# A change to a kernel

A Trainium2 kernel in raw Bass. Each change is traced through the code before it is run; then its result is given, and at the end why.

## The inputs

From the reference program:

~~~python
kernel_name = 'mk_vit_tower_postln_d1_tok_img1024_r4_a997c1'
~~~

The reference program's inputs, by name, type and shape:

~~~text
x: float32 [64, 3, 64, 64]
L0_tok_W: float32 [256, 768]
L0_tok_b: float32 [256]
L0_attn_Wq: float32 [256, 256]
L0_attn_Wk: float32 [256, 256]
L0_attn_Wv: float32 [256, 256]
L0_attn_Wo: float32 [256, 256]
L0_attn_lambda_q1: float32 [8]
L0_attn_lambda_k1: float32 [8]
L0_attn_lambda_q2: float32 [8]
L0_attn_lambda_k2: float32 [8]
L0_attn_subln_g: float32 [16]
L0_ffn_w_gate: int32 [768, 256]
L0_ffn_w_up: int32 [768, 256]
L0_ffn_w_down: int32 [256, 768]
~~~

## The kernel

This version passes the check below.

~~~python
from contextlib import ExitStack
import concourse.bass as bass
from concourse import mybir
import math
P = 128
F32 = mybir.dt.float32
F32R = mybir.dt.float32r
I32 = mybir.dt.int32
ALU = mybir.AluOpType
ACT = mybir.ActivationFunctionType
AX_X = mybir.AxisListType.X
DEPTH = 12
LAMBDA_INIT = 0.8 - 0.6 * math.exp(-0.3 * DEPTH)
EPS = 1e-5
WEIGHT_SCALE = 1.0 / 127.0
RSQRT_SEED = float(0x5F3759DF)
def vit_layer(nc, x, tok_w, wqkv, wo, w_gate, w_up, w_down, small, out):
    n_pairs, _, k_tok, pair_tokens = x.shape
    k_model, dim = wqkv.shape[1], wo.shape[2]
    k_hidden = w_down.shape[1] // dim
    hd = dim // 32
    vd = 2 * hd
    groups = 2 * n_pairs
    pairs8 = P // vd
    seq = P // pairs8
    images = P // seq
    tokens = groups * P
    chunk = 2 * P
    chunks = tokens // chunk
    tiles = chunk // P
    heads = dim // vd
    score_scale = float(hd) ** -0.5
    assert pairs8 == 8 and seq == 16 and k_model == 2 and dim == 256 and k_tok == k_hidden
    with ExitStack() as ctx:
        def sb(name, shape, dt=F32):
            return ctx.enter_context(nc.sbuf_tensor(name, shape, dt))
        def sem(name):
            return ctx.enter_context(nc.semaphore(name))
        small_sb = sb("small_sb", [P, small.shape[1]])
        part, at = {}, 0
        for name, width in small_parts(hd):
            part[name] = small_sb[:, at:at + width]
            at += width
        cos_sb, sin_sb, qmask, imask = part["cos"], part["sin"], part["query_mask"], part["image_mask"]
        ident, gain, tok_b = part["identity"], part["gain"], part["tok_b"]
        lam_in = part["lambdas"].rearrange("p (a d) -> p a d", a=4)
        gain_sb = sb("gain_sb", [P, 1])
        lam_prod = sb("lam_prod", [P, 2, hd])
        lam_sum = sb("lam_sum", [P, 2])
        lam_exp = sb("lam_exp", [P, 2])
        neg_lam = sb("neg_lam", [P, 1])
        ident_r = sb("ident_r", [P, P], F32R)
        ones = sb("ones", [P, 1])
        raw = [sb(f"raw{n}", [P, 1536]) for n in range(3)]
        tok_w_f = raw[0][:, :].rearrange("p (k m) -> p k m", k=k_tok)
        wqkv_f = raw[1][:, :].rearrange("p (k m) -> p k m", k=k_model)
        ffn_f = [raw[2][:, :], raw[0][:, :], raw[1][:, :]]
        ffn_i = [a.bitcast(I32) for a in ffn_f]
        wo_f = sb("wo_f", [P, k_model, dim])
        tok_w_hi, tok_w_lo = (sb(f"tok_w_{h}", [P, k_tok, dim], F32R) for h in ("hi", "lo"))
        wqkv_hi, wqkv_lo = (sb(f"wqkv_{h}", [P, k_model, 3 * dim], F32R) for h in ("hi", "lo"))
        wo_hi, wo_lo = (sb(f"wo_{h}", [P, k_model, dim], F32R) for h in ("hi", "lo"))
        ffn_hi, ffn_lo = ([sb(f"gate_{h}", [P, 1536], F32R), sb(f"up_{h}", [P, 1536], F32R), old[:].rearrange("p k m -> p (k m)")]
                          for h, old in (("hi", tok_w_hi), ("lo", tok_w_lo)))
        lo_abs = sb("lo_abs", [P, 768], mybir.dt.bfloat16)
        lo_sums = sb("lo_sums", [P, 6])
        lo_sum = sb("lo_sum", [P, 1])
        lo_flag = sb("lo_flag", [1, 1])
        x_f = sb("x_f", [P, 3, k_tok, pair_tokens])
        split_hi, split_lo = (sb(f"split_{h}", [P, 2 * k_tok * pair_tokens], F32R) for h in ("hi", "lo"))
        x_hi, x_lo = (a[:, :].rearrange("p (s k t) -> p s k t", s=2, k=k_tok) for a in (split_hi, split_lo))
        hid_hi, hid_lo = (a[:, :].rearrange("p (s j t) -> p s j t", s=2, j=k_hidden) for a in (split_hi, split_lo))
        hT_hi, hT_lo = (sb(f"hT_{h}", [P, k_model, tokens], F32R) for h in ("hi", "lo"))
        h1T_hi, h1T_lo = (sb(f"h1T_{h}", [P, k_model, tokens], F32R) for h in ("hi", "lo"))
        v_all = sb("v_all", [P, groups, dim])
        h1_all = sb("h1_all", [P, groups, dim])
        hT_f = sb("hT_f", [P, k_model, pair_tokens])
        qk_cos = sb("qk_cos", [P, 2 * dim])
        qk_sin = sb("qk_sin", [P, 2 * dim])
        qk_rot = sb("qk_rot", [P, 2 * dim])
        qx = sb("qx", [P, 2, images, pairs8, seq])
        kx = sb("kx", [P, 2, images, 2, seq])
        sc = sb("sc", [P, images, 2, 2, seq])
        w_diff = sb("w_diff", [P, 2, images, seq])
        row_max = sb("row_max", [P, images * 4])
        row_sum = sb("row_sum", [P, images * 4])
        row_inv = sb("row_inv", [P, images, 2, 2])
        wT = sb("wT", [P, 2 * P])
        wx = sb("wx", [P, 2, pairs8, images, seq])
        o_sq = sb("o_sq", [P, dim])
        var = sb("var", [P, heads + 1])
        rs_y = sb("rs_y", [P, heads + 1])
        rs_t = sb("rs_t", [P, heads + 1])
        o_norm = sb("o_norm", [P, dim])
        onT_f = sb("onT_f", [P, k_model, P])
        onT_hi, onT_lo = (sb(f"onT_{h}", [P, k_model, P], F32R) for h in ("hi", "lo"))
        h1T_f = sb("h1T_f", [P, k_model, P])
        stats = sb("stats", [P, 6])
        mv = sb("mv", [P, 2])
        scratch = x_f[:, :, :, :].rearrange("p n k t -> p (n k t)")
        silu_sb = scratch[:, 0:2 * chunk].rearrange("p (s t) -> p s t", s=2)
        hid_f = scratch[:, 2 * chunk:4 * chunk].rearrange("p (s t) -> p s t", s=2)
        z_res = scratch[:, 4 * chunk:8 * chunk].rearrange("p (s i t) -> p s i t", s=2, i=tiles)
        z_out = scratch[:, 8 * chunk:12 * chunk].rearrange("p (i t) -> p i t", i=4)
        z_stats = sb("z_stats", [P, tiles, 6])
        z_mv = sb("z_mv", [P, tiles, 2])
        z_var, z_root, z_tmp = sb("z_var", [P, tiles]), sb("z_root", [P, tiles]), sb("z_tmp", [P, tiles])
        bank = [ctx.enter_context(nc.psum_tensor(f"bank{n}", [P, 512], F32)) for n in range(8)]
        tok_ps = bank[0][:, :].rearrange("p (m t) -> p m t", m=k_model)
        qk_ps = bank[1][:, :]
        v_ps, h1T_ps = bank[2][:, 0:dim], bank[2][:, dim:2 * dim]
        qT_ps, kT_ps = bank[3][:, 0:dim], bank[3][:, dim:2 * dim]
        s_ps = bank[4][:, :]
        wT_ps = bank[5][:, 0:dim]
        o_ps = bank[7][:, 0:dim]
        beside_values = groups - 3
        onT_ps = [bank[7 if g < beside_values else 5][:, dim:2 * dim] for g in range(groups)]
        y_ps = [bank[{1: 0, 3: 1, 4: 3, 6: 3}.get(g, 6)][:, 0:dim] for g in range(groups)]
        def hidden_ps(n):
            return bank[n % 2 if n < taken else (0, 1, 3, 5)[(n - taken) % 4]]
        z_ps = [[bank[4][:, 0:dim], bank[4][:, dim:2 * dim] if c < chunks - 1 else bank[7][:, 0:dim]] for c in range(chunks)]
        halves, part_k = range(2), [slice(h * k_tok // 2, (h + 1) * k_tok // 2) for h in range(2)]
        x0_in, tok_w_in = ([sem(f"{what}_in{h}") for h in halves] for what in ("x0", "tok_w"))
        x_in = [sem(f"x_in{n}") for n in range(n_pairs)]
        small_in, wqkv_in, wo_in = sem("small_in"), sem("wqkv_in"), sem("wo_in")
        ffn_in = [sem(f"ffn_in{n}") for n in range(3)]
        gain_ready, lam_summed, lam_exped, kx_zeroed, ident_ready = (
            sem("gain_ready"), sem("lam_summed"), sem("lam_exped"), sem("kx_zeroed"), sem("ident_ready"))
        first_hi_ready, first_lo_ready = sem("first_hi_ready"), sem("first_lo_ready")
        wqkv_hi_ready, wqkv_lo_ready, wo_lo_ready = sem("wqkv_hi_ready"), sem("wqkv_lo_ready"), sem("wo_lo_ready")
        wo_scaled, wo_hi_ready = sem("wo_scaled"), sem("wo_hi_ready")
        ffn_hi_ready, ffn_lo_ready, lo_summed, lo_totalled, lo_flag_done, lo_flag_ready = (
            sem("ffn_hi_ready"), sem("ffn_lo_ready"), sem("lo_summed"), sem("lo_totalled"),
            sem("lo_flag_done"), sem("lo_flag_ready"))
        x_hi_ready, x_lo_ready = sem("x_hi_ready"), sem("x_lo_ready")
        tok_done, hT_f_ready, hT_hi_ready, hT_lo_ready = (
            sem("tok_done"), sem("hT_f_ready"), sem("hT_hi_ready"), sem("hT_lo_ready"))
        qkv_done, rope_done, v_saved, qkT_done, kx_ready, qx_ready = (
            sem("qkv_done"), sem("rope_done"), sem("v_saved"), sem("qkT_done"), sem("kx_ready"), sem("qx_ready"))
        s_done, s_shifted, e_ready, w_ready, wT_done, wT_saved, wx_ready, o_done = (
            sem("s_done"), sem("s_shifted"), sem("e_ready"), sem("w_ready"), sem("wT_done"),
            sem("wT_saved"), sem("wx_ready"), sem("o_done"))
        sq_ready, on_ready, onT_done, onT_f_ready, onT_hi_ready, onT_lo_ready, y_done, h1_ready = (
            sem("sq_ready"), sem("on_ready"), sem("onT_done"), sem("onT_f_ready"), sem("onT_hi_ready"),
            sem("onT_lo_ready"), sem("y_done"), sem("h1_ready"))
        h1T_done, h1T_f_ready, h1T_hi_ready, h1T_lo_ready = (
            sem("h1T_done"), sem("h1T_f_ready"), sem("h1T_hi_ready"), sem("h1T_lo_ready"))
        gate_up_done, silu_done, hid_f_ready, hid_hi_ready, hid_lo_ready, down_done, z_read, z_ready = (
            sem("gate_up_done"), sem("silu_done"), sem("hid_f_ready"), sem("hid_hi_ready"),
            sem("hid_lo_ready"), sem("down_done"), sem("z_read"), sem("z_ready"))
        stored = [sem(f"stored{n}") for n in range(4)]
        dve_own = sem("dve_own")
        act_own = sem("act_own")
        first_step, last_step = -3, groups + 3
        fork = groups - 2
        before = {8: (4, 5), 9: (8, 9), 10: (12, 13), 11: (16, 17)}
        after = {7: (0, 1, 2, 3), 8: (6, 7), 9: (10, 11), 10: (14, 15)}
        taken = 18
        down_at = {9: 0, 10: 1}
        assert groups == 8 and tiles == 2 and taken == (chunks - 1) * k_hidden
        def at_least(eng, semaphore, value):
            if value > 0:
                eng.wait_ge(semaphore, value)
        def exists(t):
            return 0 <= t < groups
        def cols(t):
            return slice(t * P, (t + 1) * P)
        def half_of(n):
            return n // 2, slice(n % 2 * 768, (n % 2 + 1) * 768)
        block = ctx.enter_context(nc.Block())
        @block.sync
        def _(sp):
            for h in halves:
                sp.dma_start(x_f[:, 0, part_k[h], :], x[0, :, part_k[h], :]).then_inc(x0_in[h], 16)
            sp.dma_start(small_sb[:, :], small).then_inc(small_in, 16)
            sp.dma_start(wqkv_f, wqkv).then_inc(wqkv_in, 16)
            sp.dma_start(x_f[:, 1, :, :], x[1]).then_inc(x_in[1], 16)
            sp.dma_start(wo_f[:, :, :], wo).then_inc(wo_in, 16)
            for n in range(2, n_pairs):
                if n == 3:
                    sp.wait_ge(first_lo_ready, 4)
                sp.dma_start(x_f[:, n % 3, :, :], x[n]).then_inc(x_in[n], 16)
            for n, w in enumerate((w_gate, w_up, w_down)):
                if n == 1:
                    sp.wait_ge(first_hi_ready, 4)
                    sp.wait_ge(first_lo_ready, 4)
                if n == 2:
                    sp.wait_ge(wqkv_hi_ready, 1)
                    sp.wait_ge(wqkv_lo_ready, 1)
                sp.dma_start(ffn_i[n], w).then_inc(ffn_in[n], 16)
            for n in range(groups):
                sp.wait_ge(z_ready, n + 1)
                sp.dma_start(out[n * P:(n + 1) * P, :], z_out[:, n % 4, :]).then_inc(stored[n % 4], 16)
            for n in range(4):
                sp.wait_ge(stored[n], 16 * (groups // 4))
        @block.gpsimd
        def _(pool):
            nc.gpsimd.memset(kx[:], 0.0).then_inc(kx_zeroed, 1)
            def minus(dst, a, b):
                return nc.gpsimd.tensor_tensor(dst, a, b, ALU.subtract)
            def patches_lo(p):
                pool.wait_ge(x_hi_ready, p)
                at_least(pool, tok_done, p - 1)
                minus(x_lo[:, p % 2], x_f[:, p % 3], x_hi[:, p % 2].bitcast(F32)).then_inc(x_lo_ready, 1)
            def norm_lo(g):
                pool.wait_ge(h1T_hi_ready, g + 1)
                minus(h1T_lo[:, :, cols(g)], h1T_f[:], h1T_hi[:, :, cols(g)].bitcast(F32)).then_inc(h1T_lo_ready, 1)
            patches_lo(1)
            for t in range(first_step, last_step + 1):
                if t == -1:
                    pool.wait_ge(wo_hi_ready, 1)
                    minus(wo_lo[:], wo_f[:], wo_hi[:].bitcast(F32)).then_inc(wo_lo_ready, 1)
                if exists(t - 3):
                    pool.wait_ge(onT_hi_ready, t - 2)
                    at_least(pool, y_done, t - 3)
                    minus(onT_lo[:], onT_f[:], onT_hi[:].bitcast(F32)).then_inc(onT_lo_ready, 1)
                if exists(t - 5) and t < groups:
                    norm_lo(t - 5)
                p = (t + 3) // 2
                if t % 2 == 1 and 1 <= p < n_pairs:
                    pool.wait_ge(hT_hi_ready, p + 1)
                    where = slice(p * 2 * P, (p + 1) * 2 * P)
                    minus(hT_lo[:, :, where], hT_f[:], hT_hi[:, :, where].bitcast(F32)).then_inc(hT_lo_ready, 1)
                p = (t + 5) // 2
                if t % 2 == 1 and 2 <= p < n_pairs:
                    patches_lo(p)
                n = t + 1
                if 0 <= n < 6:
                    w, piece = half_of(n)
                    pool.wait_ge(ffn_hi_ready, n + 1)
                    minus(ffn_lo[w][:, piece], ffn_f[w][:, piece], ffn_hi[w][:, piece].bitcast(F32)).then_inc(ffn_lo_ready, 1)
                if t >= groups - 1:
                    norm_lo(t - 4)
        @block.scalar
        def _(act):
            for h in halves:
                act.dma_start(tok_w_f[:, part_k[h], :], tok_w[:, part_k[h], :]).then_inc(tok_w_in[h], 16)
            flat = "p a b -> p (a b)"
            def copy(dst, src, **kw):
                return nc.scalar.activation(dst, src, ACT.Copy, **kw)
            for h in halves:
                act.wait_ge(x0_in[h], 16)
                copy(x_hi[:, 0, part_k[h]], x_f[:, 0, part_k[h]]).then_inc(first_hi_ready, 1)
                act.wait_ge(tok_w_in[h], 16)
                copy(tok_w_hi[:, part_k[h]], tok_w_f[:, part_k[h]]).then_inc(first_hi_ready, 1)
            act.wait_ge(small_in, 16)
            copy(ident_r[:], ident).then_inc(ident_ready, 1)
            act.wait_ge(wqkv_in, 16)
            copy(wqkv_hi[:], wqkv_f).then_inc(wqkv_hi_ready, 1)
            def patches_hi(p):
                act.wait_ge(x_in[p], 16)
                at_least(act, tok_done, p - 1)
                copy(x_hi[:, p % 2], x_f[:, p % 3]).then_inc(x_hi_ready, 1)
            patches_hi(1)
            def after_wo():
                act.wait_ge(wo_in, 16)
                act.wait_ge(gain_ready, 1)
                copy(wo_f[:], wo_f[:], scale=gain_sb[:, 0:1]).then_inc(wo_scaled, 1)
                act.wait_ge(wo_scaled, 1)
                copy(wo_hi[:], wo_f[:]).then_inc(wo_hi_ready, 1)
                act.wait_ge(lam_summed, 1)
                nc.scalar.activation(lam_exp[:, :], lam_sum[:, :], ACT.Exp).then_inc(lam_exped, 1)
            def silu(n):
                act.wait_ge(gate_up_done, n + 1)
                at_least(act, hid_f_ready, n - 1)
                nc.scalar.activation(silu_sb[:, n % 2, :], hidden_ps(n)[:, 0:chunk], ACT.Silu,
                                     scale=WEIGHT_SCALE).then_inc(silu_done, 1)
            def hidden_hi(n):
                c, j = n // k_hidden, n % k_hidden
                act.wait_ge(hid_f_ready, n + 1)
                at_least(act, down_done, (c - 1) * tiles)
                copy(hid_hi[:, c % 2, j, :], hid_f[:, n % 2, :]).then_inc(hid_hi_ready, 1)
            def squares(g):
                act.wait_ge(o_done, g + 1)
                at_least(act, on_ready, g)
                nc.scalar.activation(o_sq[:, :], o_ps, ACT.Square).then_inc(sq_ready, 1)
            def norm_hi(g):
                act.wait_ge(h1T_done, g + 1)
                at_least(act, h1T_lo_ready, g)
                h1T = h1T_ps.rearrange("p (k t) -> p k t", k=k_model)
                copy(h1T_f[:], h1T).then_inc(h1T_f_ready, 1)
                copy(h1T_hi[:, :, cols(g)], h1T).then_inc(h1T_hi_ready, 1)
            def normed_output_hi(g):
                if exists(g):
                    act.wait_ge(onT_done, g + 1)
                    at_least(act, onT_lo_ready, g)
                    at_least(act, y_done, g)
                    copy(onT_f[:].rearrange(flat), onT_ps[g]).then_inc(onT_f_ready, 1)
                    copy(onT_hi[:].rearrange(flat), onT_ps[g]).then_inc(onT_hi_ready, 1)
            for t in range(first_step, last_step + 1):
                if t < groups:
                    normed_output_hi(t - 3)
                if exists(t - 1):
                    act.wait_ge(wT_done, t)
                    at_least(act, wx_ready, t - 1)
                    copy(wT[:, :], wT_ps).then_inc(wT_saved, 1)
                if exists(t):
                    act.wait_ge(s_shifted, t + 1)
                    nc.scalar.activation(sc[:], sc[:], ACT.Exp, scale=score_scale).then_inc(e_ready, 1)
                if exists(t - 2):
                    squares(t - 2)
                if exists(t + 1):
                    act.wait_ge(qkT_done, t + 2)
                    at_least(act, s_done, t + 1)
                    if t == -1:
                        act.wait_ge(kx_zeroed, 1)
                    kT = kT_ps.rearrange("p (g m s) -> p g m s", g=2, m=images)
                    copy(kx[0:64, :, :, 0, :], kT[0:64])
                    copy(kx[64:128, :, :, 1, :], kT[64:128]).then_inc(kx_ready, 1)
                if t >= groups:
                    normed_output_hi(t - 3)
                if exists(t - 5) and groups - 2 <= t < groups:
                    norm_hi(t - 5)
                if exists(t + 1):
                    qT = qT_ps.rearrange("p (n s) -> p n s", s=seq)
                    for i in range(pairs8):
                        last = copy(qx[:, :, :, i, :].rearrange("p g m s -> p (g m) s"), qT, scale=qmask[:, i:i + 1])
                    last.then_inc(qx_ready, 1)
                p = (t + 3) // 2
                if t % 2 == 1 and p < n_pairs:
                    act.wait_ge(tok_done, p + 1)
                    if p == 0:
                        act.wait_ge(small_in, 16)
                    at_least(act, hT_lo_ready, p)
                    for k in range(k_model):
                        last = nc.scalar.activation(hT_f[:, k, :], tok_ps[:, k, :], ACT.Identity, bias=tok_b[:, k:k + 1])
                    last.then_inc(hT_f_ready, 1)
                    act.wait_ge(hT_f_ready, p + 1)
                    copy(hT_hi[:, :, p * 2 * P:(p + 1) * 2 * P], hT_f[:]).then_inc(hT_hi_ready, 1)
                if exists(t + 2):
                    act.wait_ge(qkv_done, t + 3)
                    copy(v_all[:, t + 2, :], v_ps).then_inc(v_saved, 1)
                if t == -2:
                    after_wo()
                for n in before.get(t, ()):
                    silu(n)
                for n in before.get(t, ()):
                    hidden_hi(n)
                for n in after.get(t, ()):
                    silu(n)
                    if n % 2 == 1 and n != after[t][-1]:
                        hidden_hi(n - 1)
                        hidden_hi(n)
                if exists(t - 5) and exists(t + 2):
                    norm_hi(t - 5)
                if t >= groups - 1:
                    norm_hi(t - 4)
                p = (t + 5) // 2
                if t % 2 == 1 and 2 <= p < n_pairs:
                    patches_hi(p)
                n = t + 1
                if 0 <= n < 6:
                    w, piece = half_of(n)
                    act.wait_ge(ffn_in[w], 16)
                    if w == 2:
                        act.wait_ge(tok_done, n_pairs)
                    copy(ffn_hi[w][:, piece], ffn_i[w][:, piece])
                    copy(ffn_f[w][:, piece], ffn_i[w][:, piece]).then_inc(ffn_hi_ready, 1)
                n = t
                if 0 <= n < 6:
                    w, piece = half_of(n)
                    act.wait_ge(ffn_lo_ready, n + 1)
                    at_least(act, lo_summed, n)
                    nc.scalar.activation(lo_abs[:, :], ffn_lo[w][:, piece].bitcast(F32), ACT.Abs,
                                         accum_out=lo_sums[:, n:n + 1]).then_inc(lo_summed, 1)
                for n in after.get(t, ())[-2:]:
                    hidden_hi(n)
            for n in range(taken, chunks * k_hidden):
                silu(n)
                if n > taken:
                    hidden_hi(n - 1)
            hidden_hi(chunks * k_hidden - 1)
        @block.vector
        def _(dve):
            marks = [0]
            def mark(ins):
                marks[0] += 1
                ins.then_inc(dve_own, 1)
                return marks[0]
            def need(n):
                dve.wait_ge(dve_own, n)
            def rsqrt(y, v, tmp):
                n = mark(nc.vector.tensor_scalar(y.bitcast(I32), v.bitcast(I32), 1, None, ALU.logical_shift_right))
                yield
                need(n)
                n = mark(nc.vector.tensor_scalar(y.bitcast(I32), y.bitcast(I32), -1.0, RSQRT_SEED, ALU.mult, ALU.add))
                for _ in range(3):
                    yield
                    need(n)
                    n = mark(nc.vector.scalar_tensor_tensor(tmp, y, -0.5, y, ALU.mult, ALU.mult))
                    yield
                    need(n)
                    n = mark(nc.vector.tensor_tensor(tmp, tmp, v, ALU.mult))
                    yield
                    need(n)
                    n = mark(nc.vector.scalar_tensor_tensor(y, tmp, 1.5, y, ALU.add, ALU.mult))
                need(n)
            def hidden(n):
                dve.wait_ge(silu_done, n + 1)
                at_least(dve, hid_hi_ready, n - 1)
                at_least(dve, hid_lo_ready, n - 1)
                nc.vector.tensor_tensor(hid_f[:, n % 2, :], silu_sb[:, n % 2, :], hidden_ps(n)[:, chunk:2 * chunk],
                                        ALU.mult).then_inc(hid_f_ready, 1)
            def hidden_lo(n):
                c, j = n // k_hidden, n % k_hidden
                dve.wait_ge(hid_hi_ready, n + 1)
                nc.vector.tensor_tensor(hid_lo[:, c % 2, j, :], hid_f[:, n % 2, :], hid_hi[:, c % 2, j, :].bitcast(F32),
                                        ALU.subtract).then_inc(hid_lo_ready, 1)
            def outputs(c):
                made = []
                for i in range(tiles):
                    g = c * tiles + i
                    dve.wait_ge(down_done, g + 1 if c == chunks - 1 else (c + 1) * tiles)
                    at_least(dve, z_ready, (c - 1) * tiles)
                    nc.vector.scalar_tensor_tensor(z_res[:, c % 2, i, :], z_ps[c][i], WEIGHT_SCALE * WEIGHT_SCALE,
                                                   h1_all[:, g, :], ALU.mult, ALU.add).then_inc(z_read, 1)
                    yield
                for i in range(tiles):
                    dve.wait_ge(z_read, c * tiles + i + 1)
                    made.append(mark(nc.vector.bn_stats(z_stats[:, i, :], z_res[:, c % 2, i, :])))
                yield
                for i in range(tiles):
                    need(made[i])
                    last = mark(nc.vector.bn_aggr(z_mv[:, i, :], z_stats[:, i, :]))
                yield
                need(last)
                last = mark(nc.vector.tensor_scalar(z_var[:, :], z_mv[:, :, 1], EPS, None, ALU.add))
                yield
                need(last)
                yield from rsqrt(z_root[:, :], z_var[:, :], z_tmp[:, :])
                for i in range(tiles):
                    g = c * tiles + i
                    at_least(dve, stored[g % 4], 16 * (g // 4))
                    nc.vector.tensor_scalar(z_out[:, g % 4, :], z_res[:, c % 2, i, :], z_mv[:, i, 0:1], z_root[:, i:i + 1],
                                            ALU.subtract, ALU.mult).then_inc(z_ready, 1)
                    yield
            def take(tiles_taken, *shadows):
                for first in range(0, len(tiles_taken), 2):
                    for operation in (hidden, hidden_lo):
                        for n in tiles_taken[first:first + 2]:
                            operation(n)
                            for other in shadows:
                                next(other, None)
                                next(other, None)
            for h in halves:
                dve.wait_ge(first_hi_ready, 2 * h + 1)
                nc.vector.tensor_tensor(x_lo[:, 0, part_k[h]], x_f[:, 0, part_k[h]], x_hi[:, 0, part_k[h]].bitcast(F32),
                                        ALU.subtract).then_inc(first_lo_ready, 1)
                dve.wait_ge(first_hi_ready, 2 * h + 2)
                nc.vector.tensor_tensor(tok_w_lo[:, part_k[h]], tok_w_f[:, part_k[h]], tok_w_hi[:, part_k[h]].bitcast(F32),
                                        ALU.subtract).then_inc(first_lo_ready, 1)
            dve.wait_ge(small_in, 16)
            nc.vector.tensor_scalar(gain_sb[:, :], gain, 1.0 - LAMBDA_INIT, None, ALU.mult).then_inc(gain_ready, 1)
            need(mark(nc.vector.tensor_tensor(lam_prod[:, :, :], lam_in[:, 0::2, :], lam_in[:, 1::2, :], ALU.mult)))
            nc.vector.tensor_reduce(lam_sum[:, :], lam_prod[:, :, :], AX_X, ALU.add).then_inc(lam_summed, 1)
            nc.vector.memset(ones[:, :], 1.0)
            dve.wait_ge(wqkv_hi_ready, 1)
            nc.vector.tensor_tensor(wqkv_lo[:], wqkv_f, wqkv_hi[:].bitcast(F32), ALU.subtract).then_inc(wqkv_lo_ready, 1)
            dve.wait_ge(hT_hi_ready, 1)
            nc.vector.tensor_tensor(hT_lo[:, :, 0:2 * P], hT_f[:], hT_hi[:, :, 0:2 * P].bitcast(F32),
                                    ALU.subtract).then_inc(hT_lo_ready, 1)
            ending = iter(())
            for t in range(first_step, last_step + 1):
                if t == 0:
                    dve.wait_ge(lam_exped, 1)
                    need(mark(nc.vector.tensor_tensor(neg_lam[:, :], lam_exp[:, 1:2], lam_exp[:, 0:1], ALU.subtract)))
                    need(mark(nc.vector.tensor_scalar(neg_lam[:, :], neg_lam[:, :], LAMBDA_INIT, None, ALU.subtract)))
                sc3 = sc[:].rearrange("p m g r s -> p (m g r) s")
                rms, norm = exists(t - 2), exists(t - 4)
                if t == fork:
                    dve.wait_ge(lo_summed, 6)
                    nc.vector.tensor_reduce(lo_sum[:, :], lo_sums[:, :], AX_X, ALU.add).then_inc(lo_totalled, 1)
                if exists(t):
                    dve.wait_ge(s_done, t + 1)
                    s3 = s_ps.rearrange("p (r s) -> p r s", s=seq)
                    max_made = mark(nc.vector.tensor_reduce(row_max[:, :], s3, AX_X, ALU.max))
                if norm:
                    dve.wait_ge(y_done, t - 3)
                    stats_made = mark(nc.vector.bn_stats(stats[:, :], y_ps[t - 4]))
                if exists(t):
                    need(max_made)
                    nc.vector.tensor_tensor(sc3, s3, row_max[:, :].unsqueeze(2).broadcast_to([P, images * 4, seq]),
                                            ALU.subtract).then_inc(s_shifted, 1)
                if t == fork:
                    dve.wait_ge(lo_flag_done, 1)
                    nc.vector.tensor_copy(lo_flag[:, :], hidden_ps(0)[0:1, 0:1]).then_inc(lo_flag_ready, 1)
                if exists(t):
                    dve.wait_ge(e_ready, t + 1)
                    made = mark(nc.vector.tensor_reduce(row_sum[:, :], sc3, AX_X, ALU.add))
                    need(made)
                    made = mark(nc.vector.reciprocal(row_inv[:].rearrange("p m g r -> p (m g r)"), row_sum[:, :]))
                    need(made)
                    made = mark(nc.vector.tensor_scalar(row_inv[:, :, :, 1], row_inv[:, :, :, 1], neg_lam[:, 0:1], None, ALU.mult))
                    need(made)
                    weights_made = mark(nc.vector.tensor_tensor(
                        sc3, sc3, row_inv[:].rearrange("p m g r -> p (m g r)").unsqueeze(2)
                        .broadcast_to([P, images * 4, seq]), ALU.mult))
                if exists(t):
                    need(weights_made)
                    at_least(dve, wT_done, t)
                    nc.vector.tensor_tensor(w_diff[:].rearrange("p g m s -> p m g s"), sc[:, :, :, 0, :], sc[:, :, :, 1, :],
                                            ALU.add).then_inc(w_ready, 1)
                used = slice(0 if rms else heads, heads + 1 if norm else heads)
                if rms:
                    dve.wait_ge(sq_ready, t - 1)
                    squares_made = mark(nc.vector.tensor_reduce(var[:, 0:heads], o_sq[:, :].rearrange("p (h d) -> p h d", d=vd),
                                                                AX_X, ALU.add))
                if norm:
                    need(stats_made)
                    norm_made = mark(nc.vector.bn_aggr(mv[:, :], stats[:, :]))
                if rms:
                    need(squares_made)
                    last = mark(nc.vector.tensor_scalar(var[:, 0:heads], var[:, 0:heads], 1.0 / vd, EPS, ALU.mult, ALU.add))
                if norm:
                    need(norm_made)
                    last = mark(nc.vector.tensor_scalar(var[:, heads:], mv[:, 1:2], EPS, None, ALU.add))
                root = iter(())
                if rms or norm:
                    need(last)
                    root = rsqrt(rs_y[:, used], var[:, used], rs_t[:, used])
                    next(root)
                if exists(t - 1):
                    dve.wait_ge(wT_saved, t)
                    at_least(dve, o_done, t - 1)
                    for m in range(images):
                        last = nc.vector.tensor_scalar(
                            wx[:, :, :, m, :].rearrange("p g i s -> p (g i) s"), wT[:, :].rearrange("p (n s) -> p n s", s=seq),
                            imask[:, m:m + 1], None, ALU.mult)
                        if m == images - 1:
                            last.then_inc(wx_ready, 1)
                        next(root, None)
                if t == last_step:
                    take(after[t - 1], root)
                elif t >= groups:
                    take(before[t], root, ending)
                for _ in root:
                    pass
                if rms:
                    at_least(dve, onT_done, t - 2)
                    nc.vector.tensor_tensor(o_norm[:, :].rearrange("p (h d) -> p h d", d=vd),
                                            o_ps.rearrange("p (h d) -> p h d", d=vd),
                                            rs_y[:, 0:heads].unsqueeze(2).broadcast_to([P, heads, vd]),
                                            ALU.mult).then_inc(on_ready, 1)
                if norm:
                    nc.vector.tensor_scalar(h1_all[:, t - 4, :], y_ps[t - 4], mv[:, 0:1], rs_y[:, heads:heads + 1],
                                            ALU.subtract, ALU.mult).then_inc(h1_ready, 1)
                if exists(t + 2):
                    dve.wait_ge(qkv_done, t + 3)
                    half = hd // 2
                    n = 2 * dim // hd
                    src = qk_ps.rearrange("p (n e j) -> p n e j", n=n, e=2)
                    sin_out = qk_sin[:, :].rearrange("p (n e j) -> p n e j", n=n, e=2)
                    sin_b = sin_sb.unsqueeze(1).broadcast_to([P, n, half])
                    nc.vector.scalar_tensor_tensor(sin_out[:, :, 0, :], src[:, :, 1, :], -1.0, sin_b, ALU.mult, ALU.mult)
                    next(root, None)
                    nc.vector.tensor_tensor(sin_out[:, :, 1, :], src[:, :, 0, :], sin_b, ALU.mult)
                    next(root, None)
                    made = mark(nc.vector.tensor_tensor(
                        qk_cos[:, :].rearrange("p (n d) -> p n d", n=n), qk_ps.rearrange("p (n d) -> p n d", n=n),
                        cos_sb.unsqueeze(1).broadcast_to([P, n, hd]), ALU.mult))
                    next(root, None)
                    need(made)
                    at_least(dve, qkT_done, t + 2)
                    nc.vector.tensor_tensor(qk_rot[:, :], qk_cos[:, :], qk_sin[:, :], ALU.add).then_inc(rope_done, 1)
                if t in down_at:
                    for _ in ending:
                        pass
                    ending = outputs(down_at[t])
                if t < groups:
                    take(before.get(t, ()))
                if t == last_step:
                    take(before[t], ending)
                elif t < last_step - 1:
                    take(after.get(t, ()), ending)
            for c in range(chunks - 2, chunks):
                if c == chunks - 1:
                    rest = range(taken, chunks * k_hidden)
                    for n in rest:
                        hidden(n)
                        next(ending, None)
                        if n > taken:
                            hidden_lo(n - 1)
                            next(ending, None)
                    hidden_lo(rest[-1])
                for _ in ending:
                    pass
                ending = outputs(c)
                next(ending)
                next(ending)
            for _ in ending:
                pass
        @block.tensor
        def _(pe):
            col_tiles = 4
            def tile_rows(c):
                return slice(c * P // col_tiles, (c + 1) * P // col_tiles)
            def tile_blocks(c):
                return slice(c * images // col_tiles, (c + 1) * images // col_tiles)
            def matmul(dst, a, b, first, last):
                return nc.tensor.matmul(dst, a, b, start=first, stop=last)
            def tokenise(p, feature_tiles):
                n = p % 2
                for m in feature_tiles:
                    for term, (w, patches) in enumerate(((tok_w_hi, x_hi), (tok_w_hi, x_lo), (tok_w_lo, x_hi))):
                        for k in range(k_tok):
                            if p == 0 and m == 0 and k % (k_tok // 2) == 0:
                                h = k // (k_tok // 2)
                                pe.wait_ge(first_lo_ready if term else first_hi_ready, 2 * h + (1 if term == 1 else 2))
                            last = matmul(tok_ps[:, m, :], w[:, k, m * P:(m + 1) * P], patches[:, n, k, :],
                                          term == 0 and k == 0, term == 2 and k == k_tok - 1)
                if feature_tiles[-1] == k_model - 1:
                    last.then_inc(tok_done, 1)
            def hidden(n, with_lo):
                c, j = n // k_hidden, n % k_hidden
                toks = slice(c * chunk, (c + 1) * chunk)
                if n == 1:
                    pe.wait_ge(h1_ready, 4)
                if j == 0:
                    pe.wait_ge(h1T_lo_ready, (c + 1) * tiles)
                if n == taken + 2:
                    pe.wait_ge(h1_ready, groups)
                    pe.wait_ge(onT_hi_ready, groups)
                else:
                    at_least(pe, hid_f_ready, n - 1 if n < taken + 2 else n - 3)
                for which in range(2):
                    dst = hidden_ps(n)[:, which * chunk:(which + 1) * chunk]
                    for k in range(k_model):
                        at = slice(k * k_hidden * P + j * P, k * k_hidden * P + (j + 1) * P)
                        w_hi, w_lo = ffn_hi[which][:, at], ffn_lo[which][:, at]
                        matmul(dst, w_hi, h1T_hi[:, k, toks], k == 0, False)
                        last = matmul(dst, w_hi, h1T_lo[:, k, toks], False, k == k_model - 1 and not with_lo)
                        if with_lo:
                            last = matmul(dst, w_lo, h1T_hi[:, k, toks], False, k == k_model - 1)
                last.then_inc(gate_up_done, 1)
            def down(c, with_lo):
                if c == 0:
                    pe.wait_ge(s_shifted, groups)
                if c == chunks - 1:
                    pe.wait_ge(on_ready, groups)
                at_least(pe, z_read, c * tiles)
                order = [(i, j) for i in range(tiles) for j in range(k_hidden)]
                if c == chunks - 1:
                    order = sorted(order, key=lambda step: step[1])
                for i, j in order:
                    pe.wait_ge(hid_lo_ready, c * k_hidden + j + 1)
                    w_hi, w_lo = (w[2][:, j * dim:(j + 1) * dim] for w in (ffn_hi, ffn_lo))
                    h_hi, h_lo = hid_hi[:, c % 2, j, cols(i)], hid_lo[:, c % 2, j, cols(i)]
                    matmul(z_ps[c][i], h_hi, w_hi, j == 0, False)
                    if with_lo:
                        matmul(z_ps[c][i], h_hi, w_lo, False, False)
                    last = matmul(z_ps[c][i], h_lo, w_hi, False, j == k_hidden - 1)
                    if j == k_hidden - 1:
                        last.then_inc(down_done, 1)
            def weighted_values(group):
                pe.wait_ge(wx_ready, group + 1)
                pe.wait_ge(v_saved, group + 1)
                at_least(pe, on_ready, group)
                at_least(pe, onT_hi_ready, min(group, beside_values))
                for g in range(2):
                    for i in range(pairs8):
                        col = (g * pairs8 + i) * vd
                        for c in range(col_tiles):
                            last = matmul(o_ps[tile_rows(c), col:col + vd],
                                          wx[:, g, i, tile_blocks(c), :].rearrange("p m s -> p (m s)"),
                                          v_all[:, group, col:col + vd], True, True)
                last.then_inc(o_done, 1)
            def norm_transposes(g):
                pe.wait_ge(h1_ready, g + 1)
                pe.wait_ge(v_saved, min(g + 8, groups))
                at_least(pe, h1T_hi_ready, g)
                for k in range(k_model):
                    last = nc.tensor.transpose(h1T_ps[:, k * P:(k + 1) * P], h1_all[:, g, k * P:(k + 1) * P], ident)
                last.then_inc(h1T_done, 1)
            def output_transposes(t):
                if exists(t - 3):
                    pe.wait_ge(on_ready, t - 2)
                    if t >= groups:
                        pe.wait_ge(wT_saved, groups)
                    at_least(pe, onT_hi_ready, t - 3)
                    for g in range(k_model):
                        last = nc.tensor.transpose(onT_ps[t - 3][:, g * P:(g + 1) * P], o_norm[:, g * P:(g + 1) * P], ident)
                    last.then_inc(onT_done, 1)
            def scores(t):
                if exists(t - 2) and not exists(t):
                    weighted_values(t - 2)
                if exists(t):
                    pe.wait_ge(qx_ready, t + 1)
                    pe.wait_ge(kx_ready, t + 1)
                    at_least(pe, s_shifted, t)
                    for m in range(images):
                        for g in range(2):
                            col = (m * 2 + g) * 2 * seq
                            for c in range(col_tiles):
                                last = matmul(s_ps[tile_rows(c), col:col + 2 * seq],
                                              qx[:, g, m, tile_blocks(c), :].rearrange("p i s -> p (i s)"),
                                              kx[:, g, m, :, :].rearrange("p r s -> p (r s)"), True, True)
                    last.then_inc(s_done, 1)
                if t < groups:
                    output_transposes(t)
                if exists(t - 1):
                    pe.wait_ge(w_ready, t)
                    at_least(pe, wT_saved, t - 1)
                    for g in range(2):
                        last = nc.tensor.transpose(wT_ps[:, g * P:(g + 1) * P],
                                                   w_diff[:, g, :, :].rearrange("p m s -> p (m s)"), ident)
                    last.then_inc(wT_done, 1)
                if exists(t - 2) and exists(t):
                    weighted_values(t - 2)
                if exists(t + 1):
                    pe.wait_ge(rope_done, t + 2)
                    at_least(pe, qx_ready, t + 1)
                    at_least(pe, kx_ready, t + 1)
                    for g in range(2):
                        nc.tensor.transpose(kT_ps[:, g * P:(g + 1) * P], qk_rot[:, dim + g * P:dim + (g + 1) * P], ident)
                        last = nc.tensor.transpose(qT_ps[:, g * P:(g + 1) * P], qk_rot[:, g * P:(g + 1) * P], ident)
                    last.then_inc(qkT_done, 1)
            def projections(t):
                p = (t + 3) // 2
                if t % 2 == 1 and p < n_pairs:
                    at_least(pe, hT_f_ready, p)
                    tokenise(p, (0, 1) if p == 0 else (1,))
                if exists(t + 2):
                    pe.wait_ge(hT_lo_ready, (t + 2) // 2 + 1)
                    at_least(pe, rope_done, t + 2)
                    at_least(pe, v_saved, t + 2)
                    at_least(pe, h1T_hi_ready, t - 5)
                    if t == -2:
                        pe.wait_ge(wqkv_hi_ready, 1)
                        pe.wait_ge(wqkv_lo_ready, 1)
                    at = cols(t + 2)
                    for ps, part_of in ((qk_ps, slice(0, 2 * dim)), (v_ps, slice(2 * dim, 3 * dim))):
                        for k in range(k_model):
                            matmul(ps, hT_hi[:, k, at], wqkv_hi[:, k, part_of], k == 0, False)
                            matmul(ps, hT_hi[:, k, at], wqkv_lo[:, k, part_of], False, False)
                            last = matmul(ps, hT_lo[:, k, at], wqkv_hi[:, k, part_of], False, k == k_model - 1)
                    last.then_inc(qkv_done, 1)
                p = (t + 4) // 2
                if t % 2 == 0 and 1 <= p < n_pairs:
                    pe.wait_ge(hT_f_ready, p)
                    pe.wait_ge(x_hi_ready, p)
                    pe.wait_ge(x_lo_ready, p)
                    tokenise(p, (0,))
            def output_projection(t):
                if exists(t - 3):
                    pe.wait_ge(onT_lo_ready, t - 2)
                    at_least(pe, h1_ready, {4: 0, 5: 1, 6: 0, 7: 0, 8: 3, 9: 5, 10: 6}.get(t, t - 3))
                    if t == 6:
                        pe.wait_ge(rope_done, groups)
                    if t == 7:
                        pe.wait_ge(qx_ready, groups)
                    if t == 3:
                        pe.wait_ge(wo_lo_ready, 1)
                        pe.wait_ge(ident_ready, 1)
                    for k in range(k_model):
                        matmul(y_ps[t - 3], onT_hi[:, k, :], wo_hi[:, k, :], k == 0, False)
                        matmul(y_ps[t - 3], onT_hi[:, k, :], wo_lo[:, k, :], False, False)
                        matmul(y_ps[t - 3], onT_lo[:, k, :], wo_hi[:, k, :], False, False)
                    for k in range(k_model):
                        dst = y_ps[t - 3][:, k * P:(k + 1) * P]
                        matmul(dst, hT_hi[:, k, cols(t - 3)], ident_r[:, :], False, False)
                        last = matmul(dst, hT_lo[:, k, cols(t - 3)], ident_r[:, :], False, k == k_model - 1)
                    last.then_inc(y_done, 1)
            for t in range(first_step, fork):
                scores(t)
                projections(t)
                output_projection(t)
                if exists(t - 5):
                    norm_transposes(t - 5)
            scores(fork)
            pe.wait_ge(lo_totalled, 1)
            pe.wait_ge(h1_ready, 2)
            nc.tensor.matmul(hidden_ps(0)[0:1, 0:1], lo_sum[:, :], ones[:, :], start=True, stop=True).then_inc(lo_flag_done, 1)
            norm_transposes(fork - 5)
            pe.wait_ge(lo_flag_ready, 1)
            any_lo = pe.value_load(lo_flag[:, :].bitcast(I32))
            def rest(with_lo):
                for t in range(fork, last_step + 1):
                    if t > fork:
                        scores(t)
                        if t >= groups:
                            output_transposes(t)
                        if t < groups:
                            norm_transposes(t - 5)
                    for n in before.get(t, ()):
                        hidden(n, with_lo)
                    output_projection(t)
                    if t in down_at:
                        down(down_at[t], with_lo)
                    for n in after.get(t, ()):
                        hidden(n, with_lo)
                    if t >= groups - 1:
                        norm_transposes(t - 4)
                down(chunks - 2, with_lo)
                for n in range(taken, chunks * k_hidden):
                    hidden(n, with_lo)
                down(chunks - 1, with_lo)
            with pe.If(any_lo != 0):
                rest(True)
            with pe.Else():
                rest(False)
def small_parts(hd):
    return (("cos", hd), ("sin", hd // 2), ("query_mask", 8), ("image_mask", 8), ("identity", P),
            ("gain", 1), ("tok_b", 2), ("lambdas", 4 * hd))
def layout(x, W, b, Wq, Wk, Wv, Wo, lq1, lk1, lq2, lk2, g, wg, wu, wd):
    import numpy as np
    patch, hd, seq = 16, 8, 16
    n, c, hh, ww = x.shape
    h, w = hh // patch, ww // patch
    feats = c * patch * patch
    dim = W.shape[0]
    asc = np.ascontiguousarray
    xt = x.reshape(n, c, h, patch, w, patch).transpose(1, 3, 5, 0, 2, 4).reshape(feats // P, P, n * h * w)
    xt = xt.reshape(feats // P, P, -1, 2 * P).transpose(2, 1, 0, 3)
    wt = W.reshape(dim, patch, patch, c).transpose(3, 1, 2, 0).reshape(feats // P, P, dim).transpose(1, 0, 2)
    def tiles(m):
        return m.reshape(-1, P, m.shape[1]).transpose(1, 0, 2)
    def heads(m):
        return m.reshape(dim, 2, 8, 2, hd // 2, 2).transpose(0, 1, 3, 2, 5, 4).reshape(dim, dim)
    qkv = tiles(np.concatenate([heads(Wq), heads(Wk), Wv], axis=1))
    lam = np.broadcast_to(np.concatenate([lq1, lk1, lq2, lk2])[None, :], (P, 4 * hd))
    freq = np.float32(1.0) / np.float32(0.0001) ** (np.float32(2.0) * np.arange(hd // 2, dtype=np.float32) / np.float32(hd))
    ang = (np.arange(P) % seq).astype(np.float32)[:, None] * freq.astype(np.float32)[None, :]
    cos = np.cos(ang.astype(np.float64)).astype(np.float32)
    sin = np.sin(ang.astype(np.float64)).astype(np.float32)
    part = np.arange(P)
    eight = np.arange(8)
    query_mask = ((part % 64) // hd)[:, None] == eight[None, :]
    image_mask = (part // seq)[:, None] == eight[None, :]
    parts = {"cos": np.concatenate([cos, cos], axis=1), "sin": sin, "query_mask": query_mask, "image_mask": image_mask,
             "identity": np.eye(P), "gain": np.tile(g, P // g.shape[0])[:, None], "tok_b": b.reshape(-1, P).T,
             "lambdas": lam}
    small = np.concatenate([parts[name].astype(np.float32) for name, _ in small_parts(hd)], axis=1)
    def flat(m):
        return asc(tiles(m).reshape(P, -1))
    return {
        "x": asc(xt), "tok_w": asc(wt), "wqkv": asc(qkv), "wo": asc(tiles(Wo)),
        "w_gate": flat(wg.T), "w_up": flat(wu.T), "w_down": flat(wd.T), "small": asc(small),
    }
def kernel(x, L0_tok_W, L0_tok_b, L0_attn_Wq, L0_attn_Wk, L0_attn_Wv, L0_attn_Wo, L0_attn_lambda_q1,
           L0_attn_lambda_k1, L0_attn_lambda_q2, L0_attn_lambda_k2, L0_attn_subln_g, L0_ffn_w_gate,
           L0_ffn_w_up, L0_ffn_w_down):
    import numpy as np
    import concourse.bacc as bacc
    from concourse.bass_utils import run_bass_kernel_spmd
    given = [np.asarray(a) for a in (x, L0_tok_W, L0_tok_b, L0_attn_Wq, L0_attn_Wk, L0_attn_Wv, L0_attn_Wo,
                                     L0_attn_lambda_q1, L0_attn_lambda_k1, L0_attn_lambda_q2,
                                     L0_attn_lambda_k2, L0_attn_subln_g, L0_ffn_w_gate, L0_ffn_w_up,
                                     L0_ffn_w_down)]
    arrays = {f"in_{k}": v for k, v in layout(*given).items()}
    nc = bacc.Bacc("TRN2", target_bir_lowering=False, num_devices=1)
    args = [nc.dram_tensor(k, v.shape, mybir.dt.from_np(v.dtype), kind="ExternalInput").ap() for k, v in arrays.items()]
    n_tokens, dim = x.shape[0] * 16, L0_tok_W.shape[0]
    args.append(nc.dram_tensor("out_tokens", (n_tokens, dim), F32, kind="ExternalOutput").ap())
    vit_layer(nc, *args)
    r = run_bass_kernel_spmd(nc, [arrays], core_ids=[0])
    return r.results[0]["out_tokens"].reshape(x.shape[0], 16, dim)
~~~

## The check

Each version is built for the chip and then run in the instruction-level simulator with its race detector on. The run must end, and the outputs must be finite and agree with the reference within bounds. A version can fail by a data race, a semaphore race, a deadlock, NaN or inf, wrong values, a read of memory that it has not written, or a refusal by the build. The simulator fills memory that was never written with NaN and refuses most reads of bytes that still belong to an earlier tile. The race detector takes semaphore waits and drains, with what follows from them, as order. Queue order serves between TensorE's matmuls and transposes, except in the row-tile case below; on another engine it does not order a compute instruction's write after an earlier compute instruction's read, whatever the distance. It also counts as data races, when nothing orders them, two engines on one PSUM bank and 32-partition quadrant, reads included; two matmuls from different row tiles of one tiling mode into one bank and quadrant; and two Pool instructions in which different Q7 cores both read or both write the same 16 partitions, the cores being counted from each operand's start partition. A wait on an engine's compute instruction covers its earlier compute instructions. Most reads of SBUF or PSUM bytes last written under another tensor's name are refused, padding included.

## Change 1, to the kernel above

~~~diff
--- before.py
+++ after.py
@@ -113,8 +113,10 @@
         s_ps = bank[4][:, :]
         wT_ps = bank[5][:, 0:dim]
         o_ps = bank[7][:, 0:dim]
+        first_step, last_step = -3, groups + 3
+        fork = groups - 2
         beside_values = groups - 3
-        onT_ps = [bank[7 if g < beside_values else 5][:, dim:2 * dim] for g in range(groups)]
+        onT_ps = [bank[7 if fork - 3 <= g < beside_values else 5][:, dim:2 * dim] for g in range(groups)]
         y_ps = [bank[{1: 0, 3: 1, 4: 3, 6: 3}.get(g, 6)][:, 0:dim] for g in range(groups)]
         def hidden_ps(n):
             return bank[n % 2 if n < taken else (0, 1, 3, 5)[(n - taken) % 4]]
@@ -151,8 +153,6 @@
         stored = [sem(f"stored{n}") for n in range(4)]
         dve_own = sem("dve_own")
         act_own = sem("act_own")
-        first_step, last_step = -3, groups + 3
-        fork = groups - 2
         before = {8: (4, 5), 9: (8, 9), 10: (12, 13), 11: (16, 17)}
         after = {7: (0, 1, 2, 3), 8: (6, 7), 9: (10, 11), 10: (14, 15)}
         taken = 18
@@ -288,7 +288,7 @@
                     copy(onT_f[:].rearrange(flat), onT_ps[g]).then_inc(onT_f_ready, 1)
                     copy(onT_hi[:].rearrange(flat), onT_ps[g]).then_inc(onT_hi_ready, 1)
             for t in range(first_step, last_step + 1):
-                if t < groups:
+                if fork <= t < groups:
                     normed_output_hi(t - 3)
                 if exists(t - 1):
                     act.wait_ge(wT_done, t)
@@ -307,7 +307,7 @@
                     kT = kT_ps.rearrange("p (g m s) -> p g m s", g=2, m=images)
                     copy(kx[0:64, :, :, 0, :], kT[0:64])
                     copy(kx[64:128, :, :, 1, :], kT[64:128]).then_inc(kx_ready, 1)
-                if t >= groups:
+                if not fork <= t < groups:
                     normed_output_hi(t - 3)
                 if exists(t - 5) and groups - 2 <= t < groups:
                     norm_hi(t - 5)
@@ -655,7 +655,8 @@
                 pe.wait_ge(wx_ready, group + 1)
                 pe.wait_ge(v_saved, group + 1)
                 at_least(pe, on_ready, group)
-                at_least(pe, onT_hi_ready, min(group, beside_values))
+                if group >= fork - 2:
+                    pe.wait_ge(onT_hi_ready, min(group, beside_values))
                 for g in range(2):
                     for i in range(pairs8):
                         col = (g * pairs8 + i) * vd
@@ -674,8 +675,8 @@
             def output_transposes(t):
                 if exists(t - 3):
                     pe.wait_ge(on_ready, t - 2)
-                    if t >= groups:
-                        pe.wait_ge(wT_saved, groups)
+                    if not fork <= t < groups:
+                        pe.wait_ge(wT_saved, min(t, groups))
                     at_least(pe, onT_hi_ready, t - 3)
                     for g in range(k_model):
                         last = nc.tensor.transpose(onT_ps[t - 3][:, g * P:(g + 1) * P], o_norm[:, g * P:(g + 1) * P], ident)
@@ -695,10 +696,11 @@
                                               qx[:, g, m, tile_blocks(c), :].rearrange("p i s -> p (i s)"),
                                               kx[:, g, m, :, :].rearrange("p r s -> p (r s)"), True, True)
                     last.then_inc(s_done, 1)
-                if t < groups:
+                if fork <= t < groups:
                     output_transposes(t)
                 if exists(t - 1):
                     pe.wait_ge(w_ready, t)
+                    at_least(pe, onT_hi_ready, min(t - 4, fork - 3))
                     at_least(pe, wT_saved, t - 1)
                     for g in range(2):
                         last = nc.tensor.transpose(wT_ps[:, g * P:(g + 1) * P],
@@ -762,6 +764,7 @@
                     last.then_inc(y_done, 1)
             for t in range(first_step, fork):
                 scores(t)
+                output_transposes(t)
                 projections(t)
                 output_projection(t)
                 if exists(t - 5):
~~~

### Trace

1. The hunks, in order.
 - `first_step`, `last_step` and `fork` move up. `onT_ps` takes bank 7 only for `fork - 3 <= g < beside_values`, otherwise bank 5 columns 256:512.
 - The old definitions of those three names go.
 - ACT: the early `normed_output_hi(t - 3)` is now under `fork <= t < groups`.
 - ACT: the late one is under `not fork <= t < groups`.
 - PE `weighted_values`: the wait on `onT_hi_ready` stays only for `group >= fork - 2`.
 - PE `output_transposes`: the `wT_saved` wait is now for `not fork <= t < groups`, with value `min(t, groups)`.
 - PE `scores`: the inner call to `output_transposes` is under `fork <= t < groups`. The `wT` transposes gain `at_least(pe, onT_hi_ready, min(t - 4, fork - 3))`.
 - PE main loop: `output_transposes(t)` follows `scores(t)` for t < fork.

2. Constants. `groups` is 8, `fork` 6, `last_step` 11, `beside_values` 5. Bank 7 therefore holds onT for g = 3 and 4; bank 5 holds g = 0, 1, 2, 5, 6, 7. `fork` needs only `groups`, which is set earlier, and it is defined before the comprehension. The names resolve.

3. Is each group transposed exactly once? For t = 3, 4, 5 the main loop makes g = 0, 1, 2, and the inner call is off because t < 6. For t = 6, 7 the inner call makes g = 3, 4; `scores(fork)` is called outside the loop and `scores(7)` inside `rest`. For t = 8, 9, 10 `rest` makes g = 5, 6, 7. At t = 11, g = 8 does not exist. ACT: late for t = 3..5, early for 6 and 7, late for 8..10. The counts of `onT_done` and `onT_hi_ready` reach 8, once per group.

4. Bank 5: does a PE onT write meet an ACT read of `wT_ps`? At t = 3, `scores(3)` transposes group 2 into `wT_ps`. ACT copies it at its step 3 and raises `wT_saved` to 3. `output_transposes(3)` waits `wT_saved >= min(3, 8) = 3`. At t = 5 the value is 5. At t = 8 it is 8, and it remains 8 for t = 9 and 10, where no new wT is written. Each wait covers the last wT read. Closed.

5. Bank 5, the other direction: does a wT write meet an ACT read of onT? At t = 4 the new wait has value min(0, 3) = 0, so it is skipped. Yet g = 0 was written at t = 3 and is read by two ACT copies there; the needed value is 1. What else stands between? `output_projection(3)`, which precedes `scores(4)` on PE, has `pe.wait_ge(onT_lo_ready, t - 2)`, which is 1. Pool raises that after `pool.wait_ge(onT_hi_ready, t - 2)`, also 1, and ACT raises `onT_hi_ready` on the second copy; a wait on an engine's compute instruction covers its earlier compute instructions, so `onT_f` is covered too. At t = 5 the new wait gives 1 and the projection of step 4 gives 2; at t = 6 they give 2 and 3. So the looser value is redundant, and the order comes through Pool.

6. Between successive onT writes in bank 5: t = 4 waits `onT_hi_ready >= 1`, t = 5 waits 2, t = 8 waits 5. Closed by `at_least(pe, onT_hi_ready, t - 3)`.

7. Bank 7 without the early wait: groups 0..3 write `o_ps` at t = 2..5, when no onT lies in bank 7. At t = 6, onT for g = 3 is written after `on_ready >= 4`, so DVE has read `o_ps` of group 3, and ACT's square came before that through `sq_ready`. `weighted_values(4)` then waits `onT_hi_ready >= min(4, 5) = 4`. At t = 7 group 5 waits for 5, and groups 6 and 7 also wait for 5. The ACT read of onT for g = 3 is over before PE writes group 4 or DVE reads it. Closed. The last chunk's `z_ps` in bank 7 waits `on_ready >= 8`, long after.

8. Later tenants of bank 5: `hidden_ps(21)` is bank 5. `hidden(20)`, earlier on PE, waits `onT_hi_ready >= 8`. That covers g = 7 and, on ACT, every earlier wT copy. Closed.

9. Deadlock around step t = 3..5. PE `output_transposes(t)` waits `on_ready >= t - 2`, made by DVE at step t - 1, and `wT_saved >= t` from ACT step t. ACT's wT copy needs `wT_done >= t`, which `scores(t)` gives earlier, and `wx_ready >= t - 1` from DVE step t - 1. With the early normed copy gone, nothing before it in ACT's step waits on `onT_done`. Had the early copy stayed, ACT would wait for `onT_done` while PE waited for `wT_saved`; the diff moved it.
 ACT's next waits include `s_shifted`, `o_done` and `qkT_done`. The PE work behind all of these is in `scores(t)`, before `output_transposes(t)`. The qk transposes there wait `rope_done >= t + 2`, which DVE made at step t - 1.

10. DVE at step t waits `onT_done >= t - 2` before writing `o_norm`; that is g = t - 3 of the same step, now issued after `scores(t)`. Could PE wait there on DVE work after this point? `output_transposes(t)` needs only `on_ready >= t - 2` and `wT_saved >= t`. The latter's chain through ACT needs DVE step t - 1. DVE's rope work follows later and waits `qkv_done >= t + 3`, given by `projections(t)` after the transposes. No cycle.

11. Pool step 3 waits `onT_hi_ready >= 1` before its `hT_lo` for p = 3. ACT makes that copy late in step 3, before qx and tokens, without needing Pool's step 3. PE at t = 4 needs `hT_lo_ready >= 4`; Pool reaches it. `output_projection(3)` waits for Pool after `projections(3)`, and neither waits on a later ACT step. At t = 6, ACT's early copy needs `onT_done >= 4`, `y_done >= 3` and `onT_lo_ready >= 3`; PE's t = 6 transpose skips `wT_saved` and needs only `on_ready >= 4` and `onT_hi_ready >= 3`. The chain runs.

12. Did the moved ACT copies protect anything else? The wT copy has its own `wx_ready` wait, `kx` has `s_done`, and `o_sq` has `on_ready`. `y_ps[1]` in bank 0 at t = 4 waits `onT_lo_ready >= 2`, which follows ACT's step 4 copies and so the token reads of step 3. `onT_f` and `onT_hi` are still guarded by `onT_lo_ready` and `y_done`.

13. Accumulation bits: onT and wT share bank 5, and a transpose may clear the bank's bits. The Trainium skill's PSUM page says that only bits are cleared, not data, and neither region accumulates, so the values stand. The source, shape and dtype of each transpose are unchanged.

14. Weighing: the riskiest new access is the wT transpose at t = 4 into bank 5 beside ACT's read of onT for g = 0, where the added wait has value zero. It closes through `pe.wait_ge(onT_lo_ready, t - 2)` in `output_projection(3)`. No uncovered access and no cycle was found; the forecast is a pass.

Verdict before the run: it passes the check (chance of passing: 94 in 100).

### Result

The version passed the check.

## Why change 1 passed

A near version deadlocked:

~~~text
DeadlockException: Deadlock detected!
simulate(): machine quiescent with 46 timeline(s) still parked — deadlock:
  core 0 I-114: parked on SemWait { wait: SyncWait { sync_type: semaphore, id: 156, ant_name: Some("onT_hi_ready"), wait_mode: sem_ge_imm, wait_value: Some(1), wait_reg: None }, receive_overhead_ns: 35 }
  core 0 I-2136: parked on SemWait { wait: SyncWait { sync_type: semaphore, id: 156, ant_name: Some("onT_hi_ready"), wait_mode: sem_ge_imm, wait_value: Some(1), wait_reg: None }, receive_overhead_ns: 29 }
[cut]
~~~

From that version to this one:

~~~diff
--- before.py
+++ after.py
@@ -656,5 +656,6 @@
                 pe.wait_ge(v_saved, group + 1)
                 at_least(pe, on_ready, group)
-                at_least(pe, onT_hi_ready, min(group, beside_values))
+                if group >= fork - 2:
+                    pe.wait_ge(onT_hi_ready, min(group, beside_values))
                 for g in range(2):
                     for i in range(pairs8):
~~~

The easiest place to break is `weighted_values` at t = 3. `scores(3)` now runs it for group 1 before `output_transposes(3)` makes the first onT. In the near version `at_least(pe, onT_hi_ready, min(group, beside_values))` asked for 1 there. ACT raises that semaphore only after `onT_done`, which the same PE queue raises after `scores(3)`, so PE waits on its own later work. The message shows two waits on `onT_hi_ready` with value 1. Likely one is this PE wait and the other is Pool's `pool.wait_ge(onT_hi_ready, t - 2)` at t = 3; the message does not name the engines.

`if group >= fork - 2:` limits the wait to groups 4 to 7. At t = 6 and 7 the transposes of groups 3 and 4 are issued inside `scores` before `weighted_values`, and ACT copies them before `squares`, so values 4 and 5 can arrive. Dropping the wait for groups 1 to 3 loses no order, because onT of groups 0 to 2 lies in bank 5 and only groups 3 and 4 share bank 7 with `o_ps`. The rule, from the code and the message: an in-order queue must not wait for a count that depends on its own later instruction.

The trace in hindsight. The forecast was right. Step 10 is false in one phrase: `output_transposes(t)` does not need only `on_ready` and `wT_saved`, because it also has `at_least(pe, onT_hi_ready, t - 3)`, which step 6 names. That count comes from ACT's step t - 1, so the step's conclusion stands. Step 7 decided bank 7: no onT lies there while groups 0 to 3 write `o_ps`, so the removed wait guarded nothing, and the kept ones ask for 4 and 5. Steps 9 to 11 close the cycles, with step 9 placing the work behind `o_done` ahead of `output_transposes(t)`. PE gets past that work at t = 3 to 5 only because groups 1 to 3 no longer wait on `onT_hi_ready`, which the trace did not say. The passing run settles the doubt of step 5 about the zero-valued wait at t = 4, in the simulator; the order there comes through `onT_lo_ready`. The chip was not run.

To carry over. When a PE block is moved later in its queue, check every earlier PE wait on a semaphore that this block feeds through another engine, trip by trip. Before dropping such a wait, check that the buffers it separated no longer share a PSUM bank.
